# Hand-synchronised attention + top-1 LoRA block in raw Bass: the Scalar engine's value evacuation in the projection phase, reviewed with the PSUM hand-offs around it

A Trainium2 kernel in raw Bass, reviewed for correctness before it was run.

## The reference

~~~python
import numpy as np
import jax
import jax.numpy as jnp
def _softmax(x, axis=-1):
    return jax.nn.softmax(x, axis=axis)
def _gelu(x):
    return jax.nn.gelu(x, approximate=True)
def _silu(x):
    return jax.nn.silu(x)
def _sigmoid(x):
    return jax.nn.sigmoid(x)
def _layernorm(x, axis=-1, eps=1e-05):
    m = jnp.mean(x, axis=axis, keepdims=True)
    v = jnp.var(x, axis=axis, keepdims=True)
    return (x - m) / jnp.sqrt(v + eps)
def _scatter_add(tgt, idx, src, axis=0):
    return tgt.at[idx].add(src)
def _segment_sum(src, seg, n):
    return jax.ops.segment_sum(src, seg, n)
kernel_name = 'mk_seq_postln_d1_jaxref_r8_743b20'
def setup_inputs(seed: int=0):
    np.random.seed(seed)
    _w = jnp.asarray
    def _L0_attn_setup():
        import jax, jax.numpy as jnp
        import numpy as np
        B, S, D = (2, 128, 512)
        H, KVH, HD = (32, 8, 128)
        GROUPS = H // KVH
        LAT, LH = (128, 32)
        THETA = 10000.0
        SCALE = 1.0 / float(np.sqrt(HD))
        def _rope_cos_sin(seq_len, head_dim, theta):
            inv_freq = 1.0 / theta ** (jnp.arange(0, head_dim, 2, dtype=jnp.float32) / head_dim)
            t = jnp.arange(seq_len, dtype=jnp.float32)
            freqs = jnp.outer(t, inv_freq)
            emb = jnp.concatenate([freqs, freqs], axis=-1)
            return (jnp.cos(emb), jnp.sin(emb))
        def _rotate_half(x):
            h = x.shape[-1] // 2
            return jnp.concatenate([-x[..., h:], x[..., :h]], axis=-1)
        def _apply_rope(x, cos, sin):
            return x * cos[None, None] + _rotate_half(x) * sin[None, None]
        def _causal_attn(q, k, v, scale):
            s = jnp.einsum('bhqd,bhkd->bhqk', q, k) * scale
            mask = jnp.tril(jnp.ones((q.shape[2], k.shape[2]), dtype=bool))
            s = jnp.where(mask[None, None], s, jnp.finfo(s.dtype).min)
            p = jax.nn.softmax(s, axis=-1)
            return jnp.einsum('bhqk,bhkd->bhqd', p, v)
        key = jax.random.key(seed)
        ks = jax.random.split(key, 9)
        sd = 0.02
        mk = lambda k, shape: jax.random.normal(k, shape, dtype=jnp.float32) * sd
        return {'hidden_states': jax.random.normal(ks[0], (B, S, D), dtype=jnp.float32), 'w_q': mk(ks[1], (D, H * HD)), 'w_k': mk(ks[2], (D, KVH * HD)), 'w_v': mk(ks[3], (D, KVH * HD)), 'w_o': mk(ks[4], (H * HD, D)), 'w_lq': mk(ks[5], (D, LAT)), 'w_lk': mk(ks[6], (LAT, LH * HD)), 'w_lv': mk(ks[7], (D, LH * HD)), 'w_lo': mk(ks[8], (LH * HD, D))}
    _L0_attn_in = _L0_attn_setup()
    def _L0_ffn_setup():
        import jax, jax.numpy as jnp
        import numpy as np
        R = 16
        LORA_ALPHA = 16
        SCALING = LORA_ALPHA / R
        key = jax.random.key(seed)
        kx, kr, ka = jax.random.split(key, 3)
        B, S, D, DO, E = (4, 256, 512, 512, 8)
        x = jax.random.normal(kx, (B, S, D), dtype=jnp.float32)
        bound_r = 1.0 / np.sqrt(D)
        route_w = jax.random.uniform(kr, (E, D), jnp.float32, -bound_r, bound_r)
        bound_a = 1.0 / np.sqrt(D)
        A = jax.random.uniform(ka, (E, R, D), jnp.float32, -bound_a, bound_a)
        kb = jax.random.fold_in(key, 7)
        Bw = jax.random.normal(kb, (E, DO, R), dtype=jnp.float32) * 0.02
        return {'x': x, 'route_w': route_w, 'A': A, 'Bw': Bw}
    _L0_ffn_in = _L0_ffn_setup()
    _d = {'L0_attn_hidden_states': _L0_attn_in['hidden_states'], 'L0_attn_w_q': _L0_attn_in['w_q'], 'L0_attn_w_k': _L0_attn_in['w_k'], 'L0_attn_w_v': _L0_attn_in['w_v'], 'L0_attn_w_o': _L0_attn_in['w_o'], 'L0_attn_w_lq': _L0_attn_in['w_lq'], 'L0_attn_w_lk': _L0_attn_in['w_lk'], 'L0_attn_w_lv': _L0_attn_in['w_lv'], 'L0_attn_w_lo': _L0_attn_in['w_lo'], 'L0_ffn_route_w': _L0_ffn_in['route_w'], 'L0_ffn_A': _L0_ffn_in['A'], 'L0_ffn_Bw': _L0_ffn_in['Bw']}
    _x0 = _d['L0_attn_hidden_states']
    _d['L0_attn_hidden_states'] = jax.random.normal(jax.random.fold_in(jax.random.key(seed), 1), (1, 1024, 512), dtype=_x0.dtype)
    del _x0
    return _d
def reference(L0_attn_hidden_states, L0_attn_w_q, L0_attn_w_k, L0_attn_w_v, L0_attn_w_o, L0_attn_w_lq, L0_attn_w_lk, L0_attn_w_lv, L0_attn_w_lo, L0_ffn_route_w, L0_ffn_A, L0_ffn_Bw):
    def _L0_attn_ref(hidden_states, w_q, w_k, w_v, w_o, w_lq, w_lk, w_lv, w_lo):
        import jax, jax.numpy as jnp
        import numpy as np
        B, S, D = (2, 128, 512)
        H, KVH, HD = (32, 8, 128)
        GROUPS = H // KVH
        LAT, LH = (128, 32)
        THETA = 10000.0
        SCALE = 1.0 / float(np.sqrt(HD))
        def _rope_cos_sin(seq_len, head_dim, theta):
            inv_freq = 1.0 / theta ** (jnp.arange(0, head_dim, 2, dtype=jnp.float32) / head_dim)
            t = jnp.arange(seq_len, dtype=jnp.float32)
            freqs = jnp.outer(t, inv_freq)
            emb = jnp.concatenate([freqs, freqs], axis=-1)
            return (jnp.cos(emb), jnp.sin(emb))
        def _rotate_half(x):
            h = x.shape[-1] // 2
            return jnp.concatenate([-x[..., h:], x[..., :h]], axis=-1)
        def _apply_rope(x, cos, sin):
            return x * cos[None, None] + _rotate_half(x) * sin[None, None]
        def _causal_attn(q, k, v, scale):
            s = jnp.einsum('bhqd,bhkd->bhqk', q, k) * scale
            mask = jnp.tril(jnp.ones((q.shape[2], k.shape[2]), dtype=bool))
            s = jnp.where(mask[None, None], s, jnp.finfo(s.dtype).min)
            p = jax.nn.softmax(s, axis=-1)
            return jnp.einsum('bhqk,bhkd->bhqd', p, v)
        x = hidden_states
        bsz, q_len, _ = x.shape
        q = (x @ w_q).reshape(bsz, q_len, H, HD).transpose(0, 2, 1, 3)
        k = (x @ w_k).reshape(bsz, q_len, KVH, HD).transpose(0, 2, 1, 3)
        v = (x @ w_v).reshape(bsz, q_len, KVH, HD).transpose(0, 2, 1, 3)
        lq = x @ w_lq
        lk = (lq @ w_lk).reshape(bsz, q_len, LH, HD).transpose(0, 2, 1, 3)
        lv = (x @ w_lv).reshape(bsz, q_len, LH, HD).transpose(0, 2, 1, 3)
        cos, sin = _rope_cos_sin(q_len, HD, THETA)
        q = _apply_rope(q, cos, sin)
        k = _apply_rope(k, cos, sin)
        lk = _apply_rope(lk, cos, sin)
        k = jnp.repeat(k, GROUPS, axis=1)
        v = jnp.repeat(v, GROUPS, axis=1)
        attn = _causal_attn(q, k, v, SCALE)
        lat = _causal_attn(q, lk, lv, SCALE)
        attn = attn.transpose(0, 2, 1, 3).reshape(bsz, q_len, H * HD)
        lat = lat.transpose(0, 2, 1, 3).reshape(bsz, q_len, LH * HD)
        return attn @ w_o + lat @ w_lo
    def _L0_ffn_ref(x, route_w, A, Bw):
        import jax, jax.numpy as jnp
        import numpy as np
        R = 16
        LORA_ALPHA = 16
        SCALING = LORA_ALPHA / R
        logits = jnp.einsum('bsd,ed->bse', x, route_w)
        topk_v, topk_idx = jax.lax.top_k(logits, 1)
        E = logits.shape[-1]
        route_weight = jax.nn.one_hot(topk_idx[..., 0], E, dtype=logits.dtype) * topk_v
        h = jnp.einsum('bsd,erd->bser', x, A)
        wh = route_weight[..., None] * h
        out = jnp.einsum('bser,eor->bso', wh, Bw) * SCALING
        return out
    x = L0_attn_hidden_states
    x = _layernorm(x + _L0_attn_ref(x, L0_attn_w_q, L0_attn_w_k, L0_attn_w_v, L0_attn_w_o, L0_attn_w_lq, L0_attn_w_lk, L0_attn_w_lv, L0_attn_w_lo), axis=-1)
    x = _layernorm(x + _L0_ffn_ref(x, L0_ffn_route_w, L0_ffn_A, L0_ffn_Bw), axis=-1)
    return x
_drawn_inputs = setup_inputs
def setup_inputs(seed=0):
    import zlib
    import numpy as np
    out = dict(_drawn_inputs(seed))
    spreads = {}
    factors = {'L0_attn_w_q': 5.613, 'L0_attn_w_k': 5.72, 'L0_attn_w_lq': 8.0, 'L0_attn_w_lk': 8.0}
    for name, (base, spread) in spreads.items():
        noise = np.random.default_rng([zlib.crc32(name.encode()), seed]).standard_normal(out[name].shape)
        drawn = base * np.exp(spread * noise) if base else spread * noise
        out[name] = jnp.asarray(drawn.astype(out[name].dtype))
    for name, factor in factors.items():
        out[name] = (out[name] * factor).astype(out[name].dtype)
    return out
~~~

## The kernel before

This version failed with a data race:

~~~text
PsumBankConflict: PSUM bank conflict (core 0): Activation READ(ps) and the earlier DVE READ(ps) both use PSUM bank 5, partitions 0-31, and nothing orders them: the earlier instruction is DVE instruction #13 and engine Activation is only synchronized with DVE instructions through #7. Two engines may not access one 2048-byte PSUM bank within the same 32-partition quadrant at the same time, reads included and whether or not their bytes overlap (here partitions 0-127 on DVE and 0-127 on Activation): the bank is one single-ported RAM per partition and the hardware does not arbitrate. On trn2 the NEFF runs to completion and NRT reports TRAINIUM_NC_ERROR_TYPE_PSUM_COLLISION (NRT_EXEC_COMPLETED_WITH_ERR, code 1004), a colliding read can return corrupted data and a colliding Activation or DVE write is mostly dropped; measured for every pairing of a PE write, an Activation read or write and a DVE read or write in one block, clean across quadrants and across banks. Order the two with a semaphore wait, or put them on different banks. (neuron-cc's scheduler fences such pairs, in a pass concourse does not run; Tile serializes the accesses to each PSUM bank.)
Prior Instruction I-4716 : DVE TensorTensor out=[dt.float32@probs_set+1600:[[3072, 128], [1, 64]]] in=[dt.float32@ps_set+2560:[[4096, 128], [1, 64]], dt.float32@sin_sb_set:[[512, 128], [1, 64]]] op=AluOpType.mult  update:S[rope_mul]++1
[cut]
~~~

~~~python
from contextlib import ExitStack
import numpy as np
import concourse.bass as bass
from concourse import mybir
P = 128
F32 = mybir.dt.float32
F32R = mybir.dt.float32r
BF16 = mybir.dt.bfloat16
ALU = mybir.AluOpType
ACT = mybir.ActivationFunctionType
AX = mybir.AxisListType
S, D = 1024, 512
H, KVH, HD = 32, 8, 128
E, R = 8, 16
GROUPS = KVH
PAIRS = 2
CT = D // P
ST = S // P
HALF = HD // 2
EPS = 1e-5
MASKED = -1e30
STEPS = 4
TILES = STEPS * ST
CHUNKS = TILES // 2
T_LAG = 3
P_BUFS = 3
RAW_SLOTS = 3
RAW_COLS = 1024
LOADS = ("q0", "kv", "lv0", "oa0", "ob0", "q1", "lv1", "oa1", "ob1")
POOL_LO = ("q0", "kv", "lv0", "q1", "lv1")
DVE_LO = ("oa0", "ob0", "oa1", "ob1")
UNITS = (
    [x for t in range(ST) for x in (("ql", t), ("kv", t))] + [("lv", x) for x in range(ST // 2)],
    [("ql", t) for t in range(ST)] + [("lv", x) for x in range(ST // 2)],
)
ROPES = tuple(sum(k != "lv" for k, _ in u) for u in UNITS)
LN_TILES = ST // 2
BANKS = 4
def blocks_of(tile):
    i = tile % ST
    return [(0, min(i, 3) + 1)] + ([(4, i + 1)] if i > 3 else [])
UNITS_BEFORE = [sum(len(blocks_of(t)) for t in range(n)) for n in range(TILES + 1)]
T_UNITS = UNITS_BEFORE[-1]
def pieces_of(i):
    w = P * (i + 1)
    if w <= 512:
        return [(0, w, 0)]
    first = 384 if w == 640 else 512
    return [(512 - first, first, 0), (512, w - first, first)]
def block_kernel(nc, xT, x, wlq, wq, wkv, wlk, wlv, wo, cos, sin, route_a, bwT, out):
    with ExitStack() as ctx:
        def sb(name, shape, dt=F32):
            return ctx.enter_context(nc.sbuf_tensor(name, shape, dt))
        def sem(name):
            return ctx.enter_context(nc.semaphore(name))
        ps = ctx.enter_context(nc.psum_tensor("ps", [P, 8, 512], F32))
        x_hi, x_lo = sb("x_hi", [P, CT, S], F32R), sb("x_lo", [P, CT, S], F32R)
        lq_hi, lq_lo = sb("lq_hi", [P, S], F32R), sb("lq_lo", [P, S], F32R)
        k_hi, k_lo = sb("k_hi", [P, S], F32R), sb("k_lo", [P, S], F32R)
        v_hi, v_lo = sb("v_hi", [P, ST, HD], F32R), sb("v_lo", [P, ST, HD], F32R)
        ql_hi, ql_lo = sb("ql_hi", [P, 4, S], F32R), sb("ql_lo", [P, 4, S], F32R)
        lv_hi, lv_lo = sb("lv_hi", [P, 2, ST, HD], F32R), sb("lv_lo", [P, 2, ST, HD], F32R)
        o_hi, o_lo = sb("o_hi", [P, 2, S], F32R), sb("o_lo", [P, 2, S], F32R)
        pt_hi, pt_lo = sb("pt_hi", [P, 2, ST * 256], F32R), sb("pt_lo", [P, 2, ST * 256], F32R)
        wlk_raw = sb("wlk_raw", [P, 256])
        wlk_hi, wlk_lo = sb("wlk_hi", [P, 256], F32R), sb("wlk_lo", [P, 256], F32R)
        raw = sb("raw", [P, RAW_SLOTS, RAW_COLS])
        probs = sb("probs", [P, P_BUFS, S])
        acc = sb("acc", [P, ST, D])
        cos_sb, sin_sb = sb("cos_sb", [P, ST, HALF]), sb("sin_sb", [P, ST, HALF])
        ident = sb("ident", [P, P])
        ident_b, mask_b = sb("ident_b", [P, P], BF16), sb("mask_b", [P, P], BF16)
        neg_max, row_sum, inv_sum = sb("neg_max", [P, 4]), sb("row_sum", [P, 4]), sb("inv_sum", [P, 4])
        stats = sb("stats", [P, ST, 8])
        rstd, ve, root, newton = (sb(n, [P, ST]) for n in ("rstd", "ve", "root", "newton"))
        order = sb("order", [P, E])
        route = sb("route", [P, 5, ST, E])
        top = sb("top", [P, ST])
        top2 = sb("top2", [P, ST])
        def parts(name):
            half, at, n = {"q": (1, 0, 1024), "kv": (1, 1024, 1024), "lv": (0, 0, 1024),
                           "oa": (0, 0, 1024), "ob": (0, 1024, 1024)}[name.rstrip("01")]
            return pt_hi[:, half, at:at + n], pt_lo[:, half, at:at + n]
        q_w = [p.rearrange("p (c n) -> p c n", c=CT) for p in parts("q")]
        kv_w = [p.rearrange("p (c n) -> p c n", c=CT) for p in parts("kv")]
        lv_w = [p.rearrange("p (c n) -> p c n", c=CT) for p in parts("lv")]
        o_w = [t[:, 0, :].rearrange("p (s n) -> p s n", s=STEPS) for t in (pt_hi, pt_lo)]
        names = """x_in tab_in wlq_in res_in wlk_in ffn_in const_made x_hi_made x_lo_made wlq_hi_made wlq_lo_made
            lq_mm lq_hi_made lq_lo_made w_hi w_lo_pool w_lo_dve wlk_hi_made wlk_lo_made
            ql_mm kv_mm lv_mm v_hi_made v_lo_made lv_hi_made lv_lo_made
            rope_mul rope_add rope_t rope_hi rope_lo
            scored maxed exped inverted normed turned pt_hi_made pt_lo_made pv_mm o_hi_made o_lo_made
            out_mm out_added ln_chain x1_made x1_turned x1T_made logits_mm route_chain wh_made wh_turned whT_made
            y_mm y_added ln2_chain ve_made root_made ve2_made root2_made finished stored""".split()
        q = {n: sem(n) for n in names}
        raw_in = [sem(f"raw_in{i}") for i in range(RAW_SLOTS)]
        def per_pair(g, pair, n, k):
            return g * (PAIRS * n) + (pair * n + k)
        def rope_base(g, pair, k):
            return g * sum(ROPES) + (pair * ROPES[0] + k)
        def load_landed(eng, g, name):
            i = LOADS.index(name)
            per_slot = len(LOADS) // RAW_SLOTS
            eng.wait_ge(raw_in[i % RAW_SLOTS], g * (16 * per_slot) + 16 * (i // RAW_SLOTS + 1))
        def raw_of(name):
            return raw[:, LOADS.index(name) % RAW_SLOTS, :]
        block = ctx.enter_context(nc.Block())
        @block.sync
        def _(sp):
            sp.dma_start(acc[:].rearrange("p t n -> p (t n)"), xT).then_inc(q["x_in"], 16)
            sp.dma_start(probs[:, 0, 0:512], wlq).then_inc(q["wlq_in"], 16)
            sp.dma_start(cos_sb[:], cos).then_inc(q["tab_in"], 16)
            sp.dma_start(sin_sb[:], sin).then_inc(q["tab_in"], 16)
            sp.wait_ge(q["x_lo_made"], CT)
            sp.dma_start(acc[:], x).then_inc(q["res_in"], 16)
            with sp.Fori(0, GROUPS) as g:
                for pair in range(PAIRS):
                    sp.wait_ge(q["wlk_lo_made"], per_pair(g, pair, 1, 0))
                    sp.dma_start(wlk_raw[:], wlk[g, pair]).then_inc(q["wlk_in"], 16)
                    for i, name in enumerate(LOADS):
                        if (i >= LOADS.index("q1")) != bool(pair):
                            continue
                        before = LOADS[i - RAW_SLOTS]
                        now = int(i >= RAW_SLOTS)
                        if before in POOL_LO:
                            n = POOL_LO.index(before) + 1
                            sp.wait_ge(q["w_lo_pool"], g * len(POOL_LO) + (n if now else 0))
                        else:
                            n = DVE_LO.index(before) + 1
                            sp.wait_ge(q["w_lo_dve"], g * len(DVE_LO) + (n if now else 0))
                        kind = name.rstrip("01")
                        src = {"q": lambda: wq[g, pair], "kv": lambda: wkv[g], "lv": lambda: wlv[g, pair],
                               "oa": lambda: wo[g, pair, 0], "ob": lambda: wo[g, pair, 1]}[kind]()
                        sp.dma_start(raw_of(name), src).then_inc(raw_in[i % RAW_SLOTS], 16)
            sp.wait_ge(q["w_lo_dve"], GROUPS * len(DVE_LO))
            sp.wait_ge(q["w_lo_pool"], GROUPS * len(POOL_LO))
            sp.dma_start(raw[:, 0, 0:CT * (E + E * R)], route_a).then_inc(q["ffn_in"], 16)
            sp.dma_start(raw[:, 1, 0:D], bwT).then_inc(q["ffn_in"], 16)
            for t in range(ST):
                sp.wait_ge(q["finished"], t + 1)
                sp.dma_start(out[:, t, :], acc[:, t, :]).then_inc(q["stored"], 16)
            sp.wait_ge(q["stored"], 16 * ST)
        @block.tensor
        def _(pe):
            def three(dst, hi_lo_a, hi_lo_b, first, last=False):
                (ah, al), (bh, bl) = hi_lo_a, hi_lo_b
                pe.matmul(dst, ah, bh, start=first, stop=False, skip_group_check=True)
                pe.matmul(dst, ah, bl, start=False, stop=False, skip_group_check=True)
                return pe.matmul(dst, al, bh, start=False, stop=last, skip_group_check=True)
            def x_tile(c, t):
                return [a[:, c, P * t:P * t + P] for a in (x_hi, x_lo)]
            def latent_query():
                pe.wait_ge(q["x_lo_made"], CT)
                pe.wait_ge(q["wlq_lo_made"], 1)
                for n in range(2):
                    for c in range(CT):
                        mm = three(ps[:, 4 + n, :],
                                   [a[:, 0, P * c:P * c + P] for a in (pt_hi, pt_lo)],
                                   [a[:, c, 512 * n:512 * n + 512] for a in (x_hi, x_lo)], c == 0, c == CT - 1)
                    mm.then_inc(q["lq_mm"], 1)
            def unit(g, pair, u):
                kind, t = UNITS[pair][u]
                bank = 4 + u % BANKS
                if u >= BANKS:
                    k0, t0 = UNITS[pair][u - BANKS]
                    if k0 == "ql":
                        n = sum(k != "lv" for k, _ in UNITS[pair][:u - BANKS + 1])
                        pe.wait_ge(q["rope_mul"], rope_base(g, pair, n))
                    elif k0 == "kv":
                        pe.wait_ge(q["v_lo_made"], g * ST + (t0 + 1))
                if kind == "ql":
                    if t == 0:
                        pe.wait_ge(q["w_lo_pool"], g * len(POOL_LO) + (POOL_LO.index(f"q{pair}") + 1))
                        pe.wait_ge(q["wlk_lo_made"], per_pair(g, pair, 1, 1))
                    for c in range(CT):
                        three(ps[:, bank, 0:256], x_tile(c, t), [w[:, c, :] for w in q_w], c == 0)
                    three(ps[:, bank, 256:512], [a[:, P * t:P * t + P] for a in (lq_hi, lq_lo)],
                          [wlk_hi[:], wlk_lo[:]], False, True).then_inc(q["ql_mm"], 1)
                elif kind == "kv":
                    if t == 0:
                        pe.wait_ge(q["w_lo_pool"], g * len(POOL_LO) + (POOL_LO.index("kv") + 1))
                    for c in range(CT):
                        mm = three(ps[:, bank, 0:256], x_tile(c, t), [w[:, c, :] for w in kv_w], c == 0, c == CT - 1)
                    mm.then_inc(q["kv_mm"], 1)
                else:
                    if t == 0:
                        pe.wait_ge(q["w_lo_pool"], g * len(POOL_LO) + (POOL_LO.index(f"lv{pair}") + 1))
                    for y in range(2):
                        for c in range(CT):
                            mm = three(ps[:, bank, 256 * y:256 * y + 256], x_tile(c, 2 * t + y),
                                       [w[:, c, :] for w in lv_w], c == 0 and y == 0, c == CT - 1 and y == 1)
                    mm.then_inc(q["lv_mm"], 1)
            def turn_roped(g, pair, r):
                pe.wait_ge(q["rope_add"], rope_base(g, pair, r + 1))
                if r == 0:
                    pe.wait_ge(q["out_added"], per_pair(g, pair, ST, 0))
                else:
                    if r >= 2:
                        pe.wait_ge(q["rope_lo"], rope_base(g, pair, r - 1))
                n = 4 if UNITS[pair][r][0] == "ql" else 1
                for b in range(n):
                    mm = pe.transpose(ps[:, r % 2, P * b:P * b + P], probs[:, r % P_BUFS, P * b:P * b + P], ident[:])
                mm.then_inc(q["rope_t"], 1)
            def scores(g, pair, n):
                step, i = divmod(n, ST)
                a, latent = divmod(step, 2)
                if n == 0:
                    pe.wait_ge(q["rope_lo"], rope_base(g, pair, ROPES[pair]))
                if n >= 2:
                    pe.wait_ge(q["exped"], per_pair(g, pair, TILES, n - 1))
                b0 = 2 * (n % 2)
                keys = (ql_hi[:, 2 + a, :], ql_lo[:, 2 + a, :]) if latent else (k_hi[:], k_lo[:])
                lhs = [w[:, a, P * i:P * i + P] for w in (ql_hi, ql_lo)]
                bank = ps[:, b0:b0 + 2, :].rearrange("p b n -> p (b n)")
                pieces = pieces_of(i)
                for hl in range(3):
                    for at, w, k0 in pieces:
                        pe.matmul(bank[:, at:at + w], lhs[hl == 2], keys[hl == 1][:, k0:k0 + w],
                                  start=hl == 0, stop=False, skip_group_check=True)
                end = pieces[-1][0] + pieces[-1][1]
                pe.matmul(bank[:, end - P:end], ident_b[:], mask_b[:], start=False, stop=True,
                          skip_group_check=True).then_inc(q["scored"], 1)
            def turn_probs(g, pair, n):
                pe.wait_ge(q["normed"], per_pair(g, pair, TILES, n + 1))
                for x, (b0, b1) in enumerate(blocks_of(n)):
                    u = UNITS_BEFORE[n] + x
                    if u == 0:
                        pe.wait_ge(q["lv_lo_made"], per_pair(g, pair, 4, 4))
                    elif u >= 2:
                        pe.wait_ge(q["pt_lo_made"], per_pair(g, pair, T_UNITS, u - 1))
                    for b in range(b0, b1):
                        mm = pe.transpose(ps[:, 4 + u % 2, P * (b - b0):P * (b - b0) + P],
                                          probs[:, n % P_BUFS, P * b:P * b + P], ident[:])
                    mm.then_inc(q["turned"], 1)
            def with_values(g, pair, m):
                step, c = divmod(m, ST // 2)
                a, latent = divmod(step, 2)
                pe.wait_ge(q["pt_lo_made"], per_pair(g, pair, T_UNITS, UNITS_BEFORE[2 * m + 2]))
                if m >= 2:
                    pe.wait_ge(q["o_lo_made"], per_pair(g, pair, CHUNKS, m - 1))
                vals = [w[:, a] for w in (lv_hi, lv_lo)] if latent else [v_hi[:], v_lo[:]]
                last = 2 * c + 1
                for j in range(last + 1):
                    q0 = P if j == last else 0
                    mm = three(ps[:, 6 + m % 2, q0:256], [w[:, j, :] for w in vals],
                               [w[:, m % 2, 256 * j + q0:256 * j + 256] for w in (pt_hi, pt_lo)], j == 0, j == last)
                mm.then_inc(q["pv_mm"], 1)
            def outputs(g, pair, t):
                if t == 0:
                    pe.wait_ge(q["w_lo_dve"], per_pair(g, pair, 2, 2))
                pe.wait_ge(q["o_lo_made"], per_pair(g, pair, CHUNKS, 3 * ST // 2 + t // 2 + 1))
                if t >= 4:
                    pe.wait_ge(q["out_added"], per_pair(g, pair, ST, t - 3))
                for step in range(STEPS):
                    a, latent = divmod(step, 2)
                    lhs = [w[:, a, P * t:P * t + P] for w in ((ql_hi, ql_lo) if latent else (o_hi, o_lo))]
                    mm = three(ps[:, t % 4, :], lhs, [w[:, step, :] for w in o_w], step == 0, step == STEPS - 1)
                mm.then_inc(q["out_mm"], 1)
            latent_query()
            pe.wait_ge(q["lq_lo_made"], 2)
            pe.wait_ge(q["const_made"], 6)
            with pe.Fori(0, GROUPS) as g:
                for pair in range(PAIRS):
                    for u in range(len(UNITS[pair]) + 2):
                        if u < len(UNITS[pair]):
                            unit(g, pair, u)
                        if 0 <= u - 2 < ROPES[pair]:
                            turn_roped(g, pair, u - 2)
                    for k in range(TILES + T_LAG + 1):
                        if k < TILES:
                            scores(g, pair, k)
                        m = k - 2 - T_LAG
                        if m >= 0 and m % 2 == 0:
                            with_values(g, pair, m // 2)
                        if 0 <= k - T_LAG < TILES:
                            turn_probs(g, pair, k - T_LAG)
                    with_values(g, pair, CHUNKS - 1)
                    for t in range(ST):
                        outputs(g, pair, t)
            ra = raw[:, 0, 0:CT * (E + E * R)].rearrange("p (c n) -> p c n", c=CT)
            for t in range(ST + 2):
                if t < ST:
                    pe.wait_ge(q["x1_made"], t + 1)
                    if t >= 2:
                        pe.wait_ge(q["x1T_made"], t - 1)
                    for c in range(CT):
                        mm = pe.transpose(ps[:, t % 2, P * c:P * c + P], acc[:, t, P * c:P * c + P], ident[:])
                    mm.then_inc(q["x1_turned"], 1)
                if t >= 2:
                    if t == 2:
                        pe.wait_ge(q["ffn_in"], 32)
                        pe.wait_ge(q["out_added"], GROUPS * PAIRS * ST)
                    pe.wait_ge(q["x1T_made"], t - 1)
                    for c in range(CT):
                        mm = pe.matmul(ps[:, 4 + (t - 2) // 2, 256 * (t % 2):256 * (t % 2) + E + E * R],
                                       probs[:].rearrange("p b n -> p (b n)")[:, 512 * ((t - 2) % 6) + P * c:512 * ((t - 2) % 6) + P * c + P],
                                       ra[:, c, :], start=c == 0 and t % 2 == 0, stop=c == CT - 1 and t % 2 == 1,
                                       skip_group_check=True)
                    mm.then_inc(q["logits_mm"], 1)
            for t in range(ST + 1):
                if t < ST:
                    pe.wait_ge(q["wh_made"], t + 1)
                    if t >= 2:
                        pe.wait_ge(q["whT_made"], t - 1)
                    pe.transpose(ps[:, t % 2, 0:P], raw[:, 2, P * t:P * t + P], ident[:]).then_inc(q["wh_turned"], 1)
                if t >= 1:
                    pe.wait_ge(q["whT_made"], t)
                    if t >= 3:
                        pe.wait_ge(q["y_added"], t - 2)
                    pe.matmul(ps[:, 2 + (t - 1) % 2, :], probs[:, 0, P * ((t - 1) % 2):P * ((t - 1) % 2) + P],
                              raw[:, 1, 0:D], start=True, stop=True).then_inc(q["y_mm"], 1)
        @block.scalar
        def _(act):
            def hi(dst, src):
                return nc.scalar.activation(dst, src, ACT.Copy)
            def weights_hi(g, name):
                load_landed(act, g, name)
                hi(parts(name)[0], raw_of(name)).then_inc(q["w_hi"], 1)
            xraw = acc[:].rearrange("p t n -> p (t n)").rearrange("p (c n) -> p c n", c=CT)
            act.wait_ge(q["wlq_in"], 16)
            hi(pt_hi[:, 0, 0:512], probs[:, 0, 0:512]).then_inc(q["wlq_hi_made"], 1)
            act.wait_ge(q["x_in"], 16)
            for c in range(CT):
                hi(x_hi[:, c, :], xraw[:, c, :]).then_inc(q["x_hi_made"], 1)
            for n in range(2):
                act.wait_ge(q["lq_mm"], n + 1)
                hi(lq_hi[:, 512 * n:512 * n + 512], ps[:, 4 + n, :]).then_inc(q["lq_hi_made"], 1)
            with act.Fori(0, GROUPS) as g:
                for pair in range(PAIRS):
                    act.wait_ge(q["pv_mm"], per_pair(g, pair, CHUNKS, 0))
                    act.wait_ge(q["wlk_in"], g * 32 + 16 * (pair + 1))
                    weights_hi(g, f"q{pair}")
                    hi(wlk_hi[:], wlk_raw[:]).then_inc(q["wlk_hi_made"], 1)
                    if pair == 0:
                        weights_hi(g, "kv")
                    act.wait_ge(q["out_mm"], per_pair(g, pair, ST, 0))
                    weights_hi(g, f"lv{pair}")
                    for u in range(len(UNITS[pair]) + 2):
                        if u < len(UNITS[pair]):
                            kind, t = UNITS[pair][u]
                            bank = 4 + u % BANKS
                            if kind == "kv":
                                act.wait_ge(q["kv_mm"], g * ST + (t + 1))
                                hi(v_hi[:, t, :], ps[:, bank, P:2 * P]).then_inc(q["v_hi_made"], 1)
                            if kind == "lv":
                                act.wait_ge(q["lv_mm"], per_pair(g, pair, 4, t + 1))
                                hi(lv_hi[:, :, 2 * t:2 * t + 2, :].rearrange("p a t d -> p t a d"),
                                   ps[:, bank, :].rearrange("p (t a d) -> p t a d", t=2, a=2)).then_inc(q["lv_hi_made"], 1)
                        r = u - 2
                        if 0 <= r < ROPES[pair]:
                            kind, t = UNITS[pair][r]
                            act.wait_ge(q["rope_t"], rope_base(g, pair, r + 1))
                            if kind == "ql":
                                hi(ql_hi[:, :, P * t:P * t + P],
                                   ps[:, r % 2, :].rearrange("p (a n) -> p a n", a=4)).then_inc(q["rope_hi"], 1)
                            else:
                                hi(k_hi[:, P * t:P * t + P], ps[:, r % 2, 0:P]).then_inc(q["rope_hi"], 1)
                    for k in range(TILES + T_LAG + 2):
                        if k < TILES:
                            i = k % ST
                            at, end = pieces_of(i)[0][0], pieces_of(i)[-1][0] + pieces_of(i)[-1][1]
                            bank = ps[:, 2 * (k % 2):2 * (k % 2) + 2, :].rearrange("p b n -> p (b n)")
                            act.wait_ge(q["maxed"], per_pair(g, pair, TILES, k + 1))
                            if k >= P_BUFS:
                                act.wait_ge(q["turned"], per_pair(g, pair, T_UNITS, UNITS_BEFORE[k - P_BUFS + 1]))
                            nc.scalar.activation(probs[:, k % P_BUFS, 0:P * (i + 1)], bank[:, at:end], ACT.Exp,
                                                 bias=neg_max[:, k % 4:k % 4 + 1], scale=1.0,
                                                 accum_out=row_sum[:, k % 4:k % 4 + 1]).then_inc(q["exped"], 1)
                        m = k - 2 - T_LAG
                        if m >= 0 and m % 2 == 0:
                            m //= 2
                            step, c = divmod(m, ST // 2)
                            a, latent = divmod(step, 2)
                            act.wait_ge(q["pv_mm"], per_pair(g, pair, CHUNKS, m + 1))
                            hi((ql_hi if latent else o_hi)[:, a, 256 * c:256 * c + 256],
                               ps[:, 6 + m % 2, 0:256]).then_inc(q["o_hi_made"], 1)
                            if m == CHUNKS - 2:
                                weights_hi(g, f"oa{pair}")
                                weights_hi(g, f"ob{pair}")
                        n = k - T_LAG
                        if 0 <= n < TILES:
                            for x, (b0, b1) in enumerate(blocks_of(n)):
                                u = UNITS_BEFORE[n] + x
                                act.wait_ge(q["turned"], per_pair(g, pair, T_UNITS, u + 1))
                                half = pt_hi[:, (n // 2) % 2, :].rearrange("p (j n) -> p j n", j=ST)
                                hi(half[:, b0:b1, P * (n % 2):P * (n % 2) + P],
                                   ps[:, 4 + u % 2, 0:P * (b1 - b0)].rearrange("p (j n) -> p j n", n=P)
                                   ).then_inc(q["pt_hi_made"], 1)
            def roots(signal, made):
                for half in range(2):
                    ts = slice(LN_TILES * half, LN_TILES * (half + 1))
                    act.wait_ge(q[signal], half + 1)
                    nc.scalar.activation(root[:, ts], ve[:, ts], ACT.Sqrt).then_inc(q[made], 1)
            roots("ve_made", "root_made")
            for t in range(ST):
                act.wait_ge(q["x1_turned"], t + 1)
                if t >= 6:
                    act.wait_ge(q["logits_mm"], t - 5)
                nc.scalar.activation(probs[:].rearrange("p b n -> p (b n)")[:, 512 * (t % 6):512 * (t % 6) + 512],
                                     ps[:, t % 2, :], ACT.Copy).then_inc(q["x1T_made"], 1)
            act.wait_ge(q["logits_mm"], ST)
            for t in range(ST):
                act.wait_ge(q["wh_turned"], t + 1)
                if t >= 2:
                    act.wait_ge(q["y_mm"], t - 1)
                nc.scalar.activation(probs[:, 0, P * (t % 2):P * (t % 2) + P], ps[:, t % 2, 0:P],
                                     ACT.Copy).then_inc(q["whT_made"], 1)
            roots("ve2_made", "root2_made")
        @block.gpsimd
        def _(pool):
            chain = [0]
            def link(ins):
                chain[0] += 1
                ins.then_inc(q["const_made"], 1)
                pool.wait_ge(q["const_made"], chain[0])
            link(nc.gpsimd.memset(ident[:], 0.0))
            link(nc.gpsimd.affine_select(out=ident[:], in_=ident[:], compare_op=ALU.not_equal, fill=1.0, base=0,
                                         pattern=[[-1, P]], channel_multiplier=1))
            link(nc.gpsimd.tensor_copy(ident_b[:], ident[:]))
            link(nc.gpsimd.memset(mask_b[:], 0.0))
            link(nc.gpsimd.affine_select(out=mask_b[:], in_=mask_b[:], compare_op=ALU.is_ge, fill=MASKED, base=0,
                                         pattern=[[-1, P]], channel_multiplier=1))
            link(nc.gpsimd.iota(order[:], pattern=[[-1, E]], base=E, channel_multiplier=0,
                                allow_small_or_imprecise_dtypes=True))
            def weights_lo(g, name):
                pool.wait_ge(q["w_hi"], g * len(LOADS) + (LOADS.index(name) + 1))
                h, l = parts(name)
                nc.gpsimd.tensor_tensor(l, raw_of(name), h, ALU.subtract).then_inc(q["w_lo_pool"], 1)
            with pool.Fori(0, GROUPS) as g:
                for pair in range(PAIRS):
                    weights_lo(g, f"q{pair}")
                    pool.wait_ge(q["wlk_hi_made"], per_pair(g, pair, 1, 1))
                    nc.gpsimd.tensor_tensor(wlk_lo[:], wlk_raw[:], wlk_hi[:], ALU.subtract).then_inc(q["wlk_lo_made"], 1)
                    if pair == 0:
                        weights_lo(g, "kv")
                    weights_lo(g, f"lv{pair}")
                    for r in range(ROPES[pair]):
                        n = 4 * P if UNITS[pair][r][0] == "ql" else P
                        b = probs[:, r % P_BUFS, :]
                        pool.wait_ge(q["rope_mul"], rope_base(g, pair, r + 1))
                        nc.gpsimd.tensor_tensor(b[:, 0:n], b[:, 0:n], b[:, 512:512 + n], ALU.add).then_inc(q["rope_add"], 1)
                    for k in range(TILES):
                        w = P * (k % ST + 1)
                        b = probs[:, k % P_BUFS, 0:w]
                        pool.wait_ge(q["inverted"], per_pair(g, pair, TILES, k + 1))
                        nc.gpsimd.tensor_tensor(b, b, inv_sum[:, k % 4:k % 4 + 1].to_broadcast([P, w]),
                                                ALU.mult).then_inc(q["normed"], 1)
        @block.vector
        def _(dve):
            def lo(dst, src, h):
                return nc.vector.tensor_tensor(dst, src, h, ALU.subtract)
            xraw = acc[:].rearrange("p t n -> p (t n)").rearrange("p (c n) -> p c n", c=CT)
            dve.wait_ge(q["wlq_hi_made"], 1)
            lo(pt_lo[:, 0, 0:512], probs[:, 0, 0:512], pt_hi[:, 0, 0:512]).then_inc(q["wlq_lo_made"], 1)
            for c in range(CT):
                dve.wait_ge(q["x_hi_made"], c + 1)
                lo(x_lo[:, c, :], xraw[:, c, :], x_hi[:, c, :]).then_inc(q["x_lo_made"], 1)
            for n in range(2):
                dve.wait_ge(q["lq_hi_made"], n + 1)
                lo(lq_lo[:, 512 * n:512 * n + 512], ps[:, 4 + n, :], lq_hi[:, 512 * n:512 * n + 512]
                   ).then_inc(q["lq_lo_made"], 1)
            dve.wait_ge(q["tab_in"], 32)
            dve.wait_ge(q["res_in"], 16)
            def rope(g, pair, r):
                kind, t = UNITS[pair][r]
                if kind == "ql":
                    n = sum(k == "ql" for k, _ in UNITS[pair][:r + 1])
                    dve.wait_ge(q["ql_mm"], per_pair(g, pair, ST, n))
                else:
                    dve.wait_ge(q["kv_mm"], g * ST + (t + 1))
                h = 4 if kind == "ql" else 1
                src = ps[:, 4 + r % BANKS, 0:P * h].rearrange("p (h f d) -> p h f d", h=h, f=2)
                b = probs[:, r % P_BUFS, :]
                with_cos = b[:, 0:P * h].rearrange("p (h f d) -> p (h f) d", h=h, f=2)
                with_sin = b[:, 512:512 + P * h].rearrange("p (h f d) -> p h f d", h=h, f=2)
                c_t, s_t = cos_sb[:, t:t + 1, :], sin_sb[:, t:t + 1, :]
                nc.vector.tensor_tensor(with_cos, src.rearrange("p h f d -> p (h f) d"),
                                        c_t.to_broadcast([P, 2 * h, HALF]), ALU.mult)
                nc.vector.scalar_tensor_tensor(out=with_sin[:, :, 0, :], in0=src[:, :, 1, :], scalar=-1.0,
                                               in1=s_t.to_broadcast([P, h, HALF]), op0=ALU.mult, op1=ALU.mult)
                nc.vector.tensor_tensor(with_sin[:, :, 1, :], src[:, :, 0, :],
                                        s_t.to_broadcast([P, h, HALF]), ALU.mult).then_inc(q["rope_mul"], 1)
            with dve.Fori(0, GROUPS) as g:
                for pair in range(PAIRS):
                    for u in range(len(UNITS[pair]) + 3):
                        if u < ROPES[pair]:
                            rope(g, pair, u)
                        if 0 <= u - 1 < len(UNITS[pair]):
                            kind, t = UNITS[pair][u - 1]
                            bank = 4 + (u - 1) % BANKS
                            if kind == "kv":
                                dve.wait_ge(q["v_hi_made"], g * ST + (t + 1))
                                lo(v_lo[:, t, :], ps[:, bank, P:2 * P], v_hi[:, t, :]).then_inc(q["v_lo_made"], 1)
                            if kind == "lv":
                                dve.wait_ge(q["lv_hi_made"], per_pair(g, pair, 4, t + 1))
                                lo(lv_lo[:, :, 2 * t:2 * t + 2, :].rearrange("p a t d -> p t a d"),
                                   ps[:, bank, :].rearrange("p (t a d) -> p t a d", t=2, a=2),
                                   lv_hi[:, :, 2 * t:2 * t + 2, :].rearrange("p a t d -> p t a d")
                                   ).then_inc(q["lv_lo_made"], 1)
                        r = u - 3
                        if 0 <= r < ROPES[pair]:
                            kind, t = UNITS[pair][r]
                            dve.wait_ge(q["rope_hi"], rope_base(g, pair, r + 1))
                            if kind == "ql":
                                lo(ql_lo[:, :, P * t:P * t + P], ps[:, r % 2, :].rearrange("p (a n) -> p a n", a=4),
                                   ql_hi[:, :, P * t:P * t + P]).then_inc(q["rope_lo"], 1)
                            else:
                                lo(k_lo[:, P * t:P * t + P], ps[:, r % 2, 0:P], k_hi[:, P * t:P * t + P]
                                   ).then_inc(q["rope_lo"], 1)
                    for k in range(TILES + T_LAG + 3):
                        if 0 <= k - 1 < TILES:
                            n = (k - 1) % 4
                            dve.wait_ge(q["exped"], per_pair(g, pair, TILES, k))
                            nc.vector.reciprocal(inv_sum[:, n:n + 1], row_sum[:, n:n + 1]).then_inc(q["inverted"], 1)
                        n = k - 1 - T_LAG
                        if 0 <= n < TILES:
                            for x, (b0, b1) in enumerate(blocks_of(n)):
                                u = UNITS_BEFORE[n] + x
                                dve.wait_ge(q["pt_hi_made"], per_pair(g, pair, T_UNITS, u + 1))
                                h, l = (w[:, (n // 2) % 2, :].rearrange("p (j n) -> p j n", j=ST)
                                        [:, b0:b1, P * (n % 2):P * (n % 2) + P] for w in (pt_hi, pt_lo))
                                lo(l, ps[:, 4 + u % 2, 0:P * (b1 - b0)].rearrange("p (j n) -> p j n", n=P), h
                                   ).then_inc(q["pt_lo_made"], 1)
                        m = k - 3 - T_LAG
                        if m >= 0 and m % 2 == 0:
                            m //= 2
                            step, c = divmod(m, ST // 2)
                            a, latent = divmod(step, 2)
                            h, l = (w[:, a, 256 * c:256 * c + 256] for w in ((ql_hi, ql_lo) if latent else (o_hi, o_lo)))
                            dve.wait_ge(q["o_hi_made"], per_pair(g, pair, CHUNKS, m + 1))
                            lo(l, ps[:, 6 + m % 2, 0:256], h).then_inc(q["o_lo_made"], 1)
                            if m == CHUNKS - 2:
                                for name in (f"oa{pair}", f"ob{pair}"):
                                    dve.wait_ge(q["w_hi"], g * len(LOADS) + (LOADS.index(name) + 1))
                                    lo(parts(name)[1], raw_of(name), parts(name)[0]).then_inc(q["w_lo_dve"], 1)
                        if k < TILES:
                            i = k % ST
                            at, end = pieces_of(i)[0][0], pieces_of(i)[-1][0] + pieces_of(i)[-1][1]
                            bank = ps[:, 2 * (k % 2):2 * (k % 2) + 2, :].rearrange("p b n -> p (b n)")
                            dve.wait_ge(q["scored"], per_pair(g, pair, TILES, k + 1))
                            nc.vector.tensor_reduce(neg_max[:, k % 4:k % 4 + 1], bank[:, at:end], AX.X, ALU.max,
                                                    negate=True).then_inc(q["maxed"], 1)
                    for t in range(ST):
                        dve.wait_ge(q["out_mm"], per_pair(g, pair, ST, t + 1))
                        nc.vector.tensor_tensor(acc[:, t, :], ps[:, t % 4, :], acc[:, t, :], ALU.add
                                                ).then_inc(q["out_added"], 1)
            def link(name, count, ins):
                count[0] += 1
                ins.then_inc(q[name], 1)
                dve.wait_ge(q[name], count[0])
            def moments(name, count, t):
                link(name, count, nc.vector.bn_stats(stats[:, t, 0:6], acc[:, t, :]))
                link(name, count, nc.vector.bn_aggr(stats[:, t, 6:8], stats[:, t, 0:6]))
            def var_eps(half, signal):
                ts = slice(LN_TILES * half, LN_TILES * (half + 1))
                nc.vector.tensor_scalar(ve[:, ts], stats[:, ts, 7], EPS, None, ALU.add).then_inc(q[signal], 1)
            def inverse_root(name, count, half, signal):
                ts = slice(LN_TILES * half, LN_TILES * (half + 1))
                dve.wait_ge(q[signal], half + 1)
                link(name, count, nc.vector.reciprocal(rstd[:, ts], root[:, ts]))
                link(name, count, nc.vector.tensor_tensor(newton[:, ts], rstd[:, ts], rstd[:, ts], ALU.mult))
                link(name, count, nc.vector.tensor_tensor(newton[:, ts], newton[:, ts], ve[:, ts], ALU.mult))
                link(name, count, nc.vector.tensor_scalar(newton[:, ts], newton[:, ts], -0.5, 1.5, ALU.mult, ALU.add))
                link(name, count, nc.vector.tensor_tensor(rstd[:, ts], rstd[:, ts], newton[:, ts], ALU.mult))
            def finish(count, half):
                inverse_root("ln2_chain", count, half, "root2_made")
                for t in range(LN_TILES * half, LN_TILES * (half + 1)):
                    normalize(t).then_inc(q["finished"], 1)
            def normalize(t):
                return nc.vector.tensor_scalar(acc[:, t, :], acc[:, t, :], stats[:, t, 6:7], rstd[:, t:t + 1],
                                               ALU.subtract, ALU.mult)
            dve.wait_ge(q["out_added"], GROUPS * PAIRS * ST)
            ln = [0]
            for half in range(2):
                for t in range(LN_TILES * half, LN_TILES * (half + 1)):
                    moments("ln_chain", ln, t)
                var_eps(half, "ve_made")
            for half in range(2):
                inverse_root("ln_chain", ln, half, "root_made")
                for t in range(LN_TILES * half, LN_TILES * (half + 1)):
                    normalize(t).then_inc(q["x1_made"], 1)
            def step(ins):
                chain[0] += 1
                ins.then_inc(q["route_chain"], 1)
                dve.wait_ge(q["route_chain"], chain[0])
            chain = [0]
            dve.wait_ge(q["logits_mm"], ST)
            mix = ps[:, 4:8, :].rearrange("p b (y n) -> p (b y) n", y=2)
            logits, equal, ranked, first, weight = (route[:, i] for i in range(5))
            step(nc.vector.tensor_copy(logits, mix[:, :, 0:E]))
            step(nc.vector.tensor_reduce(top[:], logits, AX.X, ALU.max))
            step(nc.vector.tensor_tensor(equal, logits, top[:, :, None].to_broadcast([P, ST, E]), ALU.is_equal))
            step(nc.vector.tensor_tensor(ranked, equal, order[:, None, :].to_broadcast([P, ST, E]), ALU.mult))
            step(nc.vector.tensor_reduce(top2[:], ranked, AX.X, ALU.max))
            step(nc.vector.tensor_tensor(first, ranked, top2[:, :, None].to_broadcast([P, ST, E]), ALU.is_equal))
            step(nc.vector.tensor_tensor(weight, first, top[:, :, None].to_broadcast([P, ST, E]), ALU.mult))
            for t in range(ST):
                nc.vector.tensor_tensor(raw[:, 2, P * t:P * t + P].rearrange("p (e r) -> p e r", e=E),
                                        mix[:, t, E:E + E * R].rearrange("p (e r) -> p e r", e=E),
                                        weight[:, t, :, None].to_broadcast([P, E, R]), ALU.mult).then_inc(q["wh_made"], 1)
            ln2 = [0]
            for half in range(2):
                for t in range(LN_TILES * half, LN_TILES * (half + 1)):
                    dve.wait_ge(q["y_mm"], t + 1)
                    nc.vector.tensor_tensor(acc[:, t, :], ps[:, 2 + t % 2, :], acc[:, t, :], ALU.add
                                            ).then_inc(q["y_added"], 1)
                    dve.wait_ge(q["y_added"], t + 1)
                    moments("ln2_chain", ln2, t)
                var_eps(half, "ve2_made")
                if half == 1:
                    finish(ln2, 0)
            finish(ln2, 1)
def rope_tables():
    inv_freq = (np.float32(1.0) / np.float32(10000.0) ** (np.arange(0, HD, 2, dtype=np.float32) / np.float32(HD)))
    angle = np.outer(np.arange(S, dtype=np.float32), inv_freq.astype(np.float32)).astype(np.float32)
    share = float(HD) ** -0.25
    tables = [(f(angle.astype(np.float64)) * share).astype(np.float32) for f in (np.cos, np.sin)]
    return [np.ascontiguousarray(t.reshape(ST, P, HALF).transpose(1, 0, 2)) for t in tables]
def kernel(**inputs):
    import concourse.bacc as bacc
    from concourse.bass_utils import run_bass_kernel_spmd
    a = {k.replace("L0_attn_", "").replace("L0_ffn_", ""): np.asarray(v) for k, v in inputs.items()}
    x = a["hidden_states"][0]
    def by_pair(w):
        return w.reshape(CT, P, GROUPS, PAIRS, 256).transpose(2, 3, 1, 0, 4).reshape(GROUPS, PAIRS, P, CT * 256)
    cos, sin = rope_tables()
    kv = np.stack([a[n].reshape(CT, P, GROUPS, HD) for n in ("w_k", "w_v")], axis=3)
    wo = np.stack([a[n].reshape(GROUPS, PAIRS, 2, HD, D) for n in ("w_o", "w_lo")], axis=4)
    arrays = {
        "xT": x.T.reshape(CT, P, S).transpose(1, 0, 2).reshape(P, CT * S),
        "x": x.reshape(ST, P, D).transpose(1, 0, 2),
        "wlq": a["w_lq"].reshape(CT, P, P).transpose(1, 0, 2).reshape(P, CT * P),
        "wq": by_pair(a["w_q"]),
        "wkv": kv.transpose(2, 1, 0, 3, 4).reshape(GROUPS, P, CT * 256),
        "wlk": a["w_lk"].reshape(P, GROUPS, PAIRS, 256).transpose(1, 2, 0, 3),
        "wlv": by_pair(a["w_lv"]),
        "wo": wo.transpose(0, 1, 2, 3, 4, 5).reshape(GROUPS, PAIRS, 2, P, 2 * D),
        "cos": cos,
        "sin": sin,
        "route_a": np.concatenate([a["route_w"], a["A"].reshape(E * R, D)]).T.reshape(CT, P, E + E * R)
                     .transpose(1, 0, 2).reshape(P, CT * (E + E * R)),
        "bwT": a["Bw"].transpose(0, 2, 1).reshape(E * R, D),
    }
    arrays = {k: np.ascontiguousarray(v) for k, v in arrays.items()}
    nc = bacc.Bacc("TRN2", target_bir_lowering=False, num_devices=1)
    args = [nc.dram_tensor(k, v.shape, F32, kind="ExternalInput").ap() for k, v in arrays.items()]
    out = nc.dram_tensor("out", (S, D), F32, kind="ExternalOutput").ap()
    block_kernel(nc, *args, out.rearrange("(t p) n -> p t n", p=P))
    r = run_bass_kernel_spmd(nc, [arrays], core_ids=[0])
    return r.results[0]["out"].reshape(1, S, D)
~~~

## The change

The kernel runs a grouped attention with a latent branch, then a routed low-rank FFN, with every engine synchronised by explicit semaphores and the fp32 operands of the attention's matmuls split into a hi and a lo float32r half. In the projection phase one PSUM bank holds both the key and the value of a tile: the Vector engine ropes the key and the Scalar engine takes the value's hi half. The edit makes the Scalar engine wait until the Vector engine has finished roping that unit, so that the two reads of the bank follow one another.

~~~diff
--- before.py
+++ after.py
@@ -339,9 +339,9 @@
                         if u < len(UNITS[pair]):
                             kind, t = UNITS[pair][u]
                             bank = 4 + u % BANKS
                             if kind == "kv":
-                                act.wait_ge(q["kv_mm"], g * ST + (t + 1))
+                                act.wait_ge(q["rope_mul"], rope_base(g, pair, u + 1))
                                 hi(v_hi[:, t, :], ps[:, bank, P:2 * P]).then_inc(q["v_hi_made"], 1)
                             if kind == "lv":
                                 act.wait_ge(q["lv_mm"], per_pair(g, pair, 4, t + 1))
                                 hi(lv_hi[:, :, 2 * t:2 * t + 2, :].rearrange("p a t d -> p t a d"),
~~~

## The check

The check is the build for the chip, then a run in the instruction-level simulator with its race detector on. The run must end, and the outputs must be finite and agree with the reference within bounds. The ways it can end:

A. it passes
B. a data race: two accesses to the same memory (SBUF, PSUM or DRAM) that nothing orders, a PSUM bank conflict among them
C. a semaphore race: a wait that different increments can meet, or an increment or clear that is not ordered with a wait and can change what the wait sees
D. deadlock or hang: instructions wait on each other for ever, whether the build finds the cycle, the simulator stops, or the run times out
E. NaN or inf turns up in an output or on the way
F. wrong values: finite, but they differ from the reference by more than the check allows
G. a read of memory that was never written or still holds another tile's data, or an access out of bounds
H. the build refuses the kernel: no space, an operand or instruction that the hardware rules do not allow, or a check of the builder such as low-precision accumulation
I. the chip stops the program with an error

## The review, before the run

**The edited wait.** A `kv` tile `t` is unit `u = 2t+1` of pair 0. All sixteen units before the `lv` ones are roped, so `rope_base(g, 0, u+1) = 24g + u + 1` is the count after that unit's third rope instruction.
- That instruction itself waited on `kv_mm`, so the matmul data is still covered.
- `v_lo` then waits on `v_hi_made`, and PE reuses the bank at `u+4` after `v_lo_made`. The reported conflict is closed.
- No cycle appears. `rope(u)` needs DVE iteration `u-1`, which needs `v_hi` of `u-2` and `rope_hi` of `u-4`. Both belong to ACT iteration `u-2`.

**Checked and found safe.**
- Banks 0–1 in the rope phase: `rope_t`, `rope_hi`, `rope_lo`, and PE waits for `rope_lo` two units back.
- `probs[r % 3]`: `rope(r)` waits for unit `r`'s matmul, which PE issues after `turn_roped(r-3)`.
- Score banks: `scored`, `maxed`, `exped`, and PE waits `exped >= n-1`.
- Banks 4–5 in attention: PE waits `pt_lo_made >= u-1`; the first use waits for all of `lv_lo_made`.
- Raw slots: each load waits for the lo pass of the slot's previous tenant. Counts are 5 Pool and 4 DVE per group, and each slot has its own semaphore.
- `neg_max`, `row_sum` and `inv_sum` have four columns each, and reuse is covered by `scored`, `maxed` and `turned`.
- Layer-norm and routing chains wait on their own semaphore between dependent DVE instructions.
- Rope signs, table scale, `wo` stacking, mask and score pieces match the reference. For `i=4` the pieces are 128..512 and 512..768, with no gap.

**Least trusted place: the end of PE's attention loop.** The loop is `for k in range(TILES + T_LAG + 1)`, so `k` runs 0..35.
- With `m = k - 2 - T_LAG = k - 5`, the last trip has `m = 30`. That is even, so it calls `with_values(g, pair, 15)`.
- After the loop stands `with_values(g, pair, CHUNKS - 1)`, which is chunk 15 again. PE therefore issues chunk 15 twice per pair, and `pv_mm` rises by 17 while every wait uses 16 (`per_pair(g, pair, CHUNKS, ...)`).

Nothing holds the second call back. It waits on `pt_lo_made >= 48` and `o_lo_made >= 14`, and both were already met for the first call. It starts 48 more matmuls into `ps[:, 6 + 15 % 2, 0:256]`, which is bank 7.

ACT at `k = 35` waits `pv_mm >= 16`, which the first call satisfies, and reads bank 7 for `o_hi_made`. DVE then reads the same bank for `o_lo_made`. No semaphore orders the second PE write against either read, on all partitions. The Trainium skill's PSUM page says that a TensorE write and another engine's read of one bank and quadrant are not arbitrated and raise a collision.

Further damage would follow:
- Pair 1 starts with `act.wait_ge(q["pv_mm"], 16)`, which the first call already meets. `weights_hi(g, "q1")` may then overwrite `pt_hi` half 1 while the second call reads it.
- ACT's wait for chunk 0 of pair 1 is `pv_mm >= 17`, already met by the duplicate. That wait alone then no longer shows that the new chunk is there.

The surplus increments cannot starve a wait, so a hang is unlikely. Wrong values would be possible, but the detector should report the unordered accesses first, at the end of group 0, pair 0. The earlier run stopped at DVE instruction #13, long before this code, so that run says nothing about it.

Chances: A 5%, B 88%, C 2%, D 2%, E 0.5%, F 1%, G 0.5%, H 0.5%, I 0.5%.

Forecast: B

## The result

The version failed with a data race.

~~~text
PsumBankConflict: PSUM bank conflict (core 0): Activation READ(ps) and the earlier PE WRITE(ps) both use PSUM bank 7, partitions 0-31, and nothing orders them: the earlier instruction is PE instruction #955 and engine Activation is only synchronized with PE instructions through #936. Two engines may not access one 2048-byte PSUM bank within the same 32-partition quadrant at the same time, reads included and whether or not their bytes overlap (here partitions 0-127 on PE and 0-127 on Activation): the bank is one single-ported RAM per partition and the hardware does not arbitrate. On trn2 the NEFF runs to completion and NRT reports TRAINIUM_NC_ERROR_TYPE_PSUM_COLLISION (NRT_EXEC_COMPLETED_WITH_ERR, code 1004), a colliding read can return corrupted data and a colliding Activation or DVE write is mostly dropped; measured for every pairing of a PE write, an Activation read or write and a DVE read or write in one block, clean across quadrants and across banks. Order the two with a semaphore wait, or put them on different banks. (neuron-cc's scheduler fences such pairs, in a pass concourse does not run; Tile serializes the accesses to each PSUM bank.)
Prior Instruction I-1580 :  PE Matmult out=[dt.float32@ps_set+3584:[[4096, 128], [1, 256]]] in=[dt.float32r@pt_hi_set+3584:[[4096, 128], [1, 256]], dt.float32r@lv_hi_set+1792:[[2048, 128], [1, 128]]] start_tensor_calc=False stop_tensor_calc=False tile_size=(128, 128) tile_position=(0, 0) 
Current Instruction I-3736 : ACT Activation wait:S[pv_mm]>=R[Activation_tmp_3199] out=[dt.float32r@ql_hi_set+1792:[[4096, 128], [1, 256]]] in=[dt.float32@ps_set+3584:[[4096, 128], [1, 256]], 0, 1, 0] func=ActivationFunctionType.Copy  update:S[o_hi_made]++1
~~~

## The repair

A later version passed the same check. Against the failing version:

~~~diff
--- before.py
+++ after.py
@@ -274,7 +274,6 @@
                             with_values(g, pair, m // 2)
                         if 0 <= k - T_LAG < TILES:
                             turn_probs(g, pair, k - T_LAG)
-                    with_values(g, pair, CHUNKS - 1)
                     for t in range(ST):
                         outputs(g, pair, t)
             ra = raw[:, 0, 0:CT * (E + E * R)].rearrange("p (c n) -> p c n", c=CT)
~~~

## Why

**The fault.** PE computes the last value chunk of a pair twice. Its attention loop is `for k in range(TILES + T_LAG + 1):`, so `k` runs from 0 to 35. With `m = k - 2 - T_LAG`, the trip `k = 35` has `m = 30`, which is even, and calls `with_values(g, pair, 15)`. After the loop stands `with_values(g, pair, CHUNKS - 1)`. `CHUNKS` is 16, so that is chunk 15 again.

**What the message names.**
- Both accesses touch `ps_set+3584`, which is 7 × 512, bank 7, the bank of `6 + 15 % 2`.
- ACT writes `ql_hi_set+1792`, which is 1024 + 768: `a = 1`, `256 * c = 768`, `c = 3`, `latent`. That is `m = 15`.
- The PE operands are `pt_hi_set+3584` (2048 + 256 × 6) and `lv_hi_set+1792` (1024 + 128 × 6). That is the first product of `j = 6` in a chunk with `m % 2 = 1` and `a = 1`, again chunk 15.

**Which of the two calls.** PE's matmuls and transposes can be counted up to the end of the first call in group 0, pair 0:
- `latent_query`: 24.
- Units: 8 × 15 + 8 × 12 + 4 × 24 = 312.
- `turn_roped`: 8 × 4 + 8 × 1 = 40.
- `scores`: 4 × 44 = 176.
- `turn_probs`: 4 × 36 = 144.
- Sixteen chunks: 4 × (6 + 12 + 18 + 24) = 240.

The sum is 936, exactly the number through which ACT is synchronized. The matmul at 936 ends the first call and carries the sixteenth `pv_mm` increment. The second call has 8 × 3 = 24 matmuls, 937 to 960, and the first product of `j = 6` is 936 + 18 + 1 = 955, the instruction in the message.

**Order of events.** ACT's wait in this trip is `per_pair(0, 0, CHUNKS, 16)` = 16. The first call meets it. The second call waits on `pt_lo_made` at 48 and `o_lo_made` at 14, the same values the first call already waited for, so PE goes straight on. It can be writing bank 7 while ACT reads the bank for `o_hi_made`. Nothing makes PE wait for that read, and nothing makes ACT wait for the second call.

**The repair.** It deletes the one line `with_values(g, pair, CHUNKS - 1)` after the loop. This is a cure. The call at `k = 35` still computes chunk 15, each pair gives sixteen `pv_mm` increments, and `outputs` still gets the sixteenth `o_lo_made` it waits for. No write to bank 7 is left between the first call and its readers.

The wait changed in this version, `act.wait_ge(q["rope_mul"], rope_base(g, pair, u + 1))`, has nothing to do with this fault. It orders ACT's value read after the rope on the same bank. This run got past the earlier conflict, and the repaired version passes with the wait unchanged.

**Not settled.** The duplicate also raises `pv_mm` to 17 in pair 0, so ACT's wait for chunk 0 of pair 1, also 17, no longer shows by itself that the chunk is there. It could also read `pt_hi` half 1 while `weights_hi(g, "q1")` writes it. The run stopped before pair 1, so both are not run. Why the checker names matmul 955 rather than another of the 24 is not shown.

## On a chip

Very likely, though no chip run is shown. The Trainium skill's page "PSUM — Partial Sum Buffer" reports that a TensorE write overlapping a ScalarE read of one bank and quadrant raises the collision error and that the read mostly returns wrong data. From the code alone, the second call also restarts the accumulation, so a read in the middle of it could take a partial sum even without a collision.

## The review in hindsight

The forecast and the cause were right. The deciding step was to run the loop bounds with numbers: "the last trip has `m = 30`. That is even, so it calls `with_values(g, pair, 15)`", and then to see the same chunk called again after the loop.

The review then checked what the second call waits on and found both values already met. That turned a harmless-looking repetition into an unordered write. It placed the conflict in bank 7, at `k = 35`, at the end of group 0, pair 0, which is what the message and the instruction count give.

One number is wrong. The review says the second call "starts 48 more matmuls". Chunk 15 has eight values of `j` and three products each, so the call issues 24. The slip did not affect the argument, but the correct count is what ties instruction 955 to the second call.

## What to carry to other kernels

When a software-pipelined loop is followed by a drain call, evaluate the last trip's index with numbers and check that the drain does not repeat work the loop already did. Compare the producer's increments per pass with the count its consumers use; here 17 against 16 would expose the extra call. Look at what a repeated producer waits on: a wait whose value was already reached holds back nothing. When a fix moves the run past its first conflict, the code behind it may not yet have been checked by any run.
